# Moving the chunk one-hot flags of the edge-sorting phase from the Vector engine to GpSimd and ScalarE, with two rank passes issued ahead

A Trainium2 kernel in raw Bass, reviewed for correctness before it was run.

## The reference

~~~python
import numpy as np
import jax
import jax.numpy as jnp
def _softmax(x, axis=-1):
    return jax.nn.softmax(x, axis=axis)
def _gelu(x):
    return jax.nn.gelu(x, approximate=True)
def _silu(x):
    return jax.nn.silu(x)
def _sigmoid(x):
    return jax.nn.sigmoid(x)
def _layernorm(x, axis=-1, eps=1e-05):
    m = jnp.mean(x, axis=axis, keepdims=True)
    v = jnp.var(x, axis=axis, keepdims=True)
    return (x - m) / jnp.sqrt(v + eps)
def _scatter_add(tgt, idx, src, axis=0):
    return tgt.at[idx].add(src)
def _segment_sum(src, seg, n):
    return jax.ops.segment_sum(src, seg, n)
kernel_name = 'mk_gnn_preln_d2_gnn_r8_2175cc'
def setup_inputs(seed: int=0):
    np.random.seed(seed)
    _w = jnp.asarray
    def _rec_inputs():
        import jax
        import jax.numpy as jnp
        _gk = jax.random.key(seed)
        x = -4.176e-05 + 0.08273 * jax.random.normal(jax.random.fold_in(_gk, 1), (12500, 64), jnp.float32)
        _s = jax.random.randint(jax.random.fold_in(_gk, 2), (200000,), 0, 12500, jnp.int32)
        _d = jax.random.randint(jax.random.fold_in(_gk, 3), (200000,), 0, 12500, jnp.int32)
        _loop = jnp.arange(12500, dtype=jnp.int32)
        src = jnp.concatenate([_s, _d, _loop])
        dst = jnp.concatenate([_d, _s, _loop])
        _o = jnp.argsort(dst, stable=True)
        src = src[_o]
        dst = dst[_o]
        edge_attr_4 = 0.000398945 + 1.00003 * jax.random.normal(jax.random.fold_in(_gk, 11), (412500, 4), jnp.float32)
        return (x, src, dst, edge_attr_4)
    x, src, dst, edge_attr_4 = _rec_inputs()
    def _L0_gnn_setup():
        import jax, jax.numpy as jnp
        import numpy as np
        MIN_NORM = 1e-15
        C = 1.0
        ALPHA = 0.2
        def artanh(x):
            x = jnp.clip(x, -1.0 + 1e-07, 1.0 - 1e-07)
            return 0.5 * (jnp.log1p(x) - jnp.log1p(-x))
        def _norm(x):
            return jnp.maximum(jnp.linalg.norm(x, axis=-1, keepdims=True), MIN_NORM)
        def mobius_matvec(m, x, c):
            sqrt_c = jnp.sqrt(c)
            x_norm = _norm(x)
            mx = x @ m.T
            mx_norm = _norm(mx)
            res = jnp.tanh(mx_norm / x_norm * artanh(sqrt_c * x_norm)) * mx / (mx_norm * sqrt_c)
            return jnp.where(jnp.all(mx == 0, axis=-1, keepdims=True), 0.0, res)
        def mobius_add(x, y, c):
            x2 = jnp.sum(x * x, -1, keepdims=True)
            y2 = jnp.sum(y * y, -1, keepdims=True)
            xy = jnp.sum(x * y, -1, keepdims=True)
            num = (1 + 2 * c * xy + c * y2) * x + (1 - c * x2) * y
            denom = 1 + 2 * c * xy + c * c * x2 * y2
            return num / jnp.maximum(denom, MIN_NORM)
        def sqdist(p1, p2, c):
            sqrt_c = jnp.sqrt(c)
            d = artanh(sqrt_c * jnp.linalg.norm(mobius_add(-p1, p2, c), axis=-1)) * 2.0 / sqrt_c
            return d * d
        def logmap0(p, c):
            sqrt_c = jnp.sqrt(c)
            p_norm = _norm(p)
            return p / p_norm / sqrt_c * artanh(sqrt_c * p_norm)
        def expmap0(u, c):
            sqrt_c = jnp.sqrt(c)
            u_norm = _norm(u)
            return jnp.tanh(sqrt_c * u_norm) * u / (sqrt_c * u_norm)
        def proj(x, c):
            norm = _norm(x)
            maxnorm = (1.0 - 0.004) / jnp.sqrt(c)
            return jnp.where(norm > maxnorm, x / norm * maxnorm, x)
        N, E, D_IN, D_OUT = (6250, 150000, 64, 64)
        key = jax.random.key(seed)
        k1, k2, k3, k4 = jax.random.split(key, 4)
        u = 0.1 * jax.random.normal(k1, (N, D_IN), jnp.float32)
        x = proj(expmap0(u, C), C)
        row = jnp.concatenate([jnp.arange(N, dtype=jnp.int32), jax.random.randint(k2, (E - N,), 0, N, dtype=jnp.int32)])
        col = jax.random.randint(k3, (E,), 0, N, dtype=jnp.int32)
        edge = jnp.stack([row, col])
        limit = float(np.sqrt(2.0) * np.sqrt(6.0 / (D_IN + D_OUT)))
        weight = jax.random.uniform(k4, (D_OUT, D_IN), jnp.float32, -limit, limit)
        return {'input': x, 'edge': edge, 'weight': weight}
    _L0_gnn_all = _L0_gnn_setup()
    _L0_gnn_in = {k: v for k, v in _L0_gnn_all.items() if k in ('weight',)}
    del _L0_gnn_all
    def _L1_gnn_setup():
        import jax, jax.numpy as jnp
        import numpy as np
        EPS = 1e-05
        def _bn_relu(x, gamma, beta):
            mu = jnp.mean(x, axis=0)
            var = jnp.mean((x - mu) ** 2, axis=0)
            return jax.nn.relu(gamma * (x - mu) / jnp.sqrt(var + EPS) + beta)
        key = jax.random.key(seed)
        ks = jax.random.split(key, 12)
        N, E, D, DE = (12500, 200000, 64, 4)
        h = jax.random.normal(ks[0], (N, D), dtype=jnp.float32)
        edge_index = jax.random.randint(ks[1], (2, E), 0, N, dtype=jnp.int64)
        edge_attr = jax.random.normal(ks[2], (E, DE), dtype=jnp.float32)
        def lin(k, fin, fout):
            s = 1.0 / np.sqrt(fin)
            kw, kb = jax.random.split(k)
            W = jax.random.uniform(kw, (fin, fout), minval=-s, maxval=s, dtype=jnp.float32)
            b = jax.random.uniform(kb, (fout,), minval=-s, maxval=s, dtype=jnp.float32)
            return (W, b)
        Wm1, bm1 = lin(ks[3], 2 * D + DE, D)
        Wm2, bm2 = lin(ks[4], D, D)
        Wu1, bu1 = lin(ks[5], 2 * D, D)
        Wu2, bu2 = lin(ks[6], D, D)
        ones = jnp.ones((D,), jnp.float32)
        zeros = jnp.zeros((D,), jnp.float32)
        return {'h': h, 'edge_index': edge_index, 'edge_attr': edge_attr, 'Wm1': Wm1, 'bm1': bm1, 'gm1': ones, 'betm1': zeros, 'Wm2': Wm2, 'bm2': bm2, 'gm2': ones, 'betm2': zeros, 'Wu1': Wu1, 'bu1': bu1, 'gu1': ones, 'betu1': zeros, 'Wu2': Wu2, 'bu2': bu2, 'gu2': ones, 'betu2': zeros}
    _L1_gnn_all = _L1_gnn_setup()
    _L1_gnn_in = {k: v for k, v in _L1_gnn_all.items() if k in ('Wm1', 'bm1', 'gm1', 'betm1', 'Wm2', 'bm2', 'gm2', 'betm2', 'Wu1', 'bu1', 'gu1', 'betu1', 'Wu2', 'bu2', 'gu2', 'betu2')}
    del _L1_gnn_all
    return {'x': x, 'src': src, 'dst': dst, 'edge_attr_4': edge_attr_4, 'L0_gnn_weight': _L0_gnn_in['weight'], 'L1_gnn_Wm1': _L1_gnn_in['Wm1'], 'L1_gnn_bm1': _L1_gnn_in['bm1'], 'L1_gnn_gm1': _L1_gnn_in['gm1'], 'L1_gnn_betm1': _L1_gnn_in['betm1'], 'L1_gnn_Wm2': _L1_gnn_in['Wm2'], 'L1_gnn_bm2': _L1_gnn_in['bm2'], 'L1_gnn_gm2': _L1_gnn_in['gm2'], 'L1_gnn_betm2': _L1_gnn_in['betm2'], 'L1_gnn_Wu1': _L1_gnn_in['Wu1'], 'L1_gnn_bu1': _L1_gnn_in['bu1'], 'L1_gnn_gu1': _L1_gnn_in['gu1'], 'L1_gnn_betu1': _L1_gnn_in['betu1'], 'L1_gnn_Wu2': _L1_gnn_in['Wu2'], 'L1_gnn_bu2': _L1_gnn_in['bu2'], 'L1_gnn_gu2': _L1_gnn_in['gu2'], 'L1_gnn_betu2': _L1_gnn_in['betu2']}
def reference(x, src, dst, edge_attr_4, L0_gnn_weight, L1_gnn_Wm1, L1_gnn_bm1, L1_gnn_gm1, L1_gnn_betm1, L1_gnn_Wm2, L1_gnn_bm2, L1_gnn_gm2, L1_gnn_betm2, L1_gnn_Wu1, L1_gnn_bu1, L1_gnn_gu1, L1_gnn_betu1, L1_gnn_Wu2, L1_gnn_bu2, L1_gnn_gu2, L1_gnn_betu2):
    import jax
    import jax.numpy as jnp
    def _L0_gnn_ref(input, edge, weight):
        import jax, jax.numpy as jnp
        import numpy as np
        MIN_NORM = 1e-15
        C = 1.0
        ALPHA = 0.2
        def artanh(x):
            x = jnp.clip(x, -1.0 + 1e-07, 1.0 - 1e-07)
            return 0.5 * (jnp.log1p(x) - jnp.log1p(-x))
        def _norm(x):
            return jnp.maximum(jnp.linalg.norm(x, axis=-1, keepdims=True), MIN_NORM)
        def mobius_matvec(m, x, c):
            sqrt_c = jnp.sqrt(c)
            x_norm = _norm(x)
            mx = x @ m.T
            mx_norm = _norm(mx)
            res = jnp.tanh(mx_norm / x_norm * artanh(sqrt_c * x_norm)) * mx / (mx_norm * sqrt_c)
            return jnp.where(jnp.all(mx == 0, axis=-1, keepdims=True), 0.0, res)
        def mobius_add(x, y, c):
            x2 = jnp.sum(x * x, -1, keepdims=True)
            y2 = jnp.sum(y * y, -1, keepdims=True)
            xy = jnp.sum(x * y, -1, keepdims=True)
            num = (1 + 2 * c * xy + c * y2) * x + (1 - c * x2) * y
            denom = 1 + 2 * c * xy + c * c * x2 * y2
            return num / jnp.maximum(denom, MIN_NORM)
        def sqdist(p1, p2, c):
            sqrt_c = jnp.sqrt(c)
            d = artanh(sqrt_c * jnp.linalg.norm(mobius_add(-p1, p2, c), axis=-1)) * 2.0 / sqrt_c
            return d * d
        def logmap0(p, c):
            sqrt_c = jnp.sqrt(c)
            p_norm = _norm(p)
            return p / p_norm / sqrt_c * artanh(sqrt_c * p_norm)
        def expmap0(u, c):
            sqrt_c = jnp.sqrt(c)
            u_norm = _norm(u)
            return jnp.tanh(sqrt_c * u_norm) * u / (sqrt_c * u_norm)
        def proj(x, c):
            norm = _norm(x)
            maxnorm = (1.0 - 0.004) / jnp.sqrt(c)
            return jnp.where(norm > maxnorm, x / norm * maxnorm, x)
        N = input.shape[0]
        h = mobius_matvec(weight, input, C)
        dist = sqdist(h[edge[0]], h[edge[1]], C)[None, :]
        edge_h = C / (C + dist)
        h_e = logmap0(h, C)
        edge_h_e = logmap0(edge_h, C)[0]
        edge_e = jnp.exp(-jax.nn.leaky_relu(edge_h_e, ALPHA))
        e_rowsum = jax.ops.segment_sum(edge_e, edge[0], num_segments=N)[:, None]
        h_prime = jax.ops.segment_sum(edge_e[:, None] * h_e[edge[1]], edge[0], num_segments=N)
        out = jax.nn.elu(h_prime / e_rowsum)
        return proj(expmap0(out, C), C)
    def _L1_gnn_ref(h, edge_index, edge_attr, Wm1, bm1, gm1, betm1, Wm2, bm2, gm2, betm2, Wu1, bu1, gu1, betu1, Wu2, bu2, gu2, betu2):
        import jax, jax.numpy as jnp
        import numpy as np
        EPS = 1e-05
        def _bn_relu(x, gamma, beta):
            mu = jnp.mean(x, axis=0)
            var = jnp.mean((x - mu) ** 2, axis=0)
            return jax.nn.relu(gamma * (x - mu) / jnp.sqrt(var + EPS) + beta)
        N = h.shape[0]
        src = edge_index[0]
        dst = edge_index[1]
        x = jnp.concatenate([h[src], h[dst], edge_attr], axis=-1)
        x = _bn_relu(x @ Wm1 + bm1, gm1, betm1)
        msg = _bn_relu(x @ Wm2 + bm2, gm2, betm2)
        aggr = jax.ops.segment_sum(msg, src, num_segments=N)
        u = jnp.concatenate([h, aggr], axis=-1)
        u = _bn_relu(u @ Wu1 + bu1, gu1, betu1)
        out = _bn_relu(u @ Wu2 + bu2, gu2, betu2)
        return out
    edge_index = jnp.stack([src, dst])
    h = jnp.maximum(_layernorm(x, axis=-1), 0.0)
    x = x + _L0_gnn_ref(h, edge_index, L0_gnn_weight)
    h = jnp.maximum(_layernorm(x, axis=-1), 0.0)
    x = x + _L1_gnn_ref(h, edge_index, edge_attr_4, L1_gnn_Wm1, L1_gnn_bm1, L1_gnn_gm1, L1_gnn_betm1, L1_gnn_Wm2, L1_gnn_bm2, L1_gnn_gm2, L1_gnn_betm2, L1_gnn_Wu1, L1_gnn_bu1, L1_gnn_gu1, L1_gnn_betu1, L1_gnn_Wu2, L1_gnn_bu2, L1_gnn_gu2, L1_gnn_betu2)
    return x
_drawn_inputs = setup_inputs
def setup_inputs(seed=0):
    import zlib
    import numpy as np
    out = dict(_drawn_inputs(seed))
    spreads = {'L1_gnn_gm1': (1.0, 0.2),
     'L1_gnn_betm1': (0.0, 0.1),
     'L1_gnn_gm2': (1.0, 0.2),
     'L1_gnn_betm2': (0.0, 0.1),
     'L1_gnn_gu1': (1.0, 0.2),
     'L1_gnn_betu1': (0.0, 0.1),
     'L1_gnn_gu2': (1.0, 0.2),
     'L1_gnn_betu2': (0.0, 0.1)}
    factors = {}
    for name, (base, spread) in spreads.items():
        noise = np.random.default_rng([zlib.crc32(name.encode()), seed]).standard_normal(out[name].shape)
        drawn = base * np.exp(spread * noise) if base else spread * noise
        out[name] = jnp.asarray(drawn.astype(out[name].dtype))
    for name, factor in factors.items():
        out[name] = (out[name] * factor).astype(out[name].dtype)
    return out
~~~

## The kernel before

This version passed the check below.

Parts that the change does not touch are left out, as marked.

~~~python
from contextlib import ExitStack
import numpy as np
import concourse.bass as bass
from concourse import mybir
F32 = mybir.dt.float32
BF16 = mybir.dt.bfloat16
I32 = mybir.dt.int32
U16 = mybir.dt.uint16
ALU = mybir.AluOpType
ACT = mybir.ActivationFunctionType
AX = mybir.AxisListType.X
ds = bass.ds
P = 128
N, D, E = 12500, 64, 412500
NCH = -(-N // P)
NC = NCH + 1
NFAKE = NCH * P
NROW = NC * P
COLS = 3224
LASTE = E - (P - 1) * COLS
UNIT = 31
RB = 4 * UNIT
NRB = COLS // RB
PIECE = COLS // 4
REC = 8
TB = 16
NPAIRS = (E + NCH * (2 * P - 1 + 7)) // (2 * P) + 1
NBLK = -(-2 * NPAIRS // TB)
NBLK += NBLK % 2
NT = NBLK * TB
SLOTS = NT * P
NPR = NT // 2
TCOL = -(-NPR // P)
ROW = 68
INVLAM, SQ, LAM, REAL = D, D + 1, D + 2, D + 3
NIT = 7
CPI = NCH // NIT
AGW = D + 1
EPS = 1e-5
BIG = 28900
CLIP = float(np.float32(1.0 - 1e-7))
MAXNORM = 1.0 - 0.004
assert COLS == NRB * RB and NCH == NIT * CPI
def build(nc, x, src, dst, attr, w0t, wm1, bm1, gm1, betm1, wm2, bm2, gm2, betm2,
          wu1, bu1, gu1, betu1, wu2, bu2, gu2, betu2, out):
    ctx = ExitStack()
    dram = lambda name, shape, dt: nc.dram_tensor(name, shape, dt, kind="Internal").ap()
# ... lines 48 to 57 left out
    with ctx:
        def sb(name, shape, dt=F32):
            return ctx.enter_context(nc.sbuf_tensor(name, shape, dt))
        phase_sems = []
        def sem(name):
            s = nc.alloc_semaphore(name)
# ... lines 64 to 70 left out
        X = sb("X", [P, NCH, D])
        HA = sb("HA", [P, NC * (D + AGW)])
        HB = HA[:, 0:NC * D]
        AG = HA[:, NC * D:NC * (D + AGW)]
# ... lines 75 to 93 left out
        ps = ctx.enter_context(nc.psum_tensor("ps", [P, 4096], F32))
        passed = {e: nc.alloc_semaphore(f"passed_{e}") for e in ("v", "a", "p", "t", "s")}
        def hold(eng, who, s, value):
            eng.wait_ge(s, value)
            eng.sem_inc(passed[who], 1)
        def chain(eng, s, loop=False):
            k = [0]
            def link(ins):
# ... lines 102 to 119 left out
        with nc.Block() as block:
# ... lines 121 to 140 left out
            def _(v):
                v.memset(X[:, :, :], 0.0).then_inc(s_c, 1)
                v.wait_ge(s_p, 10)
                v.tensor_copy(iota_f[:, :], iota_i[:, :]).then_inc(s_c, 1)
                v.tensor_copy(iota_b[:, :], iota_i[:, :]).then_inc(s_c, 1)
                v.tensor_copy(ident_b[:, :], ident[:, :]).then_inc(s_c, 1)
                v.wait_ge(s_ip, 1)
# ... lines 148 to 187 left out
        TMP = AG[:, 0:NCH * D].rearrange("p (c d) -> p c d", d=D)
        MX = take(NCH * D)
        ROWS = take(NC * ROW).rearrange("p (c w) -> p c w", w=ROW)
# ... lines 191 to 196 left out
        NPAIR = CPI // 2
# ... lines 198 to 200 left out
        with nc.Block() as block:
# ... lines 202 to 263 left out
            def _(a):
# ... lines 265 to 272 left out
                a.wait_ge(s_v, 29)
                a.activation(LP, RT, ACT.Ln, bias=1.0).then_inc(s_a, 1)
                a.activation(LM, RT, ACT.Ln, bias=1.0, scale=-1.0).then_inc(s_a, 1)
                a.wait_ge(s_v, 47)
                a.activation(T1, RC, ACT.Tanh).then_inc(s_a, 1)
                a.wait_ge(s_v, 55)
                a.activation(HN, T1, ACT.Sqrt).then_inc(s_a, 1)
                a.wait_ge(s_v, 60)
                a.activation(LP, RT, ACT.Ln, bias=1.0).then_inc(s_a, 1)
                a.activation(LM, RT, ACT.Ln, bias=1.0, scale=-1.0).then_inc(s_a, 1)
            @block.tensor
            def _(t):
# ... lines 285 to 298 left out
        S = HA[:, COLS:COLS + COLS // 2].bitcast(BF16)
        PC = HA[:, COLS + COLS // 2:3 * COLS].bitcast(BF16).rearrange("p (j c) -> p j c", c=3)
        J = 26
        NS = COLS // J
        L = 8
        NW = 4
        GJ = J // 2
        CH = 15
        DUMP = NBLK * P * TB
        assert COLS == NS * J and NS % 2 == 0
        assert J * P + (L - 1) * NC <= NW * P * L and NW * P * L == 2 * P * TB
        WS = NW * P
        MID = WS * L // 2
        DH = [take(J * WS // 2, BF16) for _ in range(2)]
# ... lines 313 to 317 left out
        EX = [take(J * CH * L // 2, BF16) for _ in range(2)]
        EX4 = [e.rearrange("p (j c l) -> p j c l", c=CH, l=L) for e in EX]
        JNC = J * NC // 2
        B = [HA[:, 3 * COLS + b * JNC:3 * COLS + (b + 1) * JNC].bitcast(BF16) for b in range(2)]
# ... lines 322 to 326 left out
        PA = [take(J * 12 // 2, BF16).rearrange("p (j q a) -> p j q a", q=3, a=4) for _ in range(2)]
        OHL = [take(J * L // 2, BF16).rearrange("p (j l) -> p j l", l=L) for _ in range(2)]
        same = take(2 * GJ * GJ // 2, BF16)
        same4 = same.rearrange("p (g j k) -> p g j k", g=2, j=GJ)
        earlier_f = take(GJ * GJ)
        earlier = take(GJ * GJ // 2 + 1, BF16)[:, 0:GJ * GJ]
        wp = [take(J) for _ in range(2)]
        sel, seg_f = take(J), [take(J) for _ in range(2)]
        q_i, sg_i, l_i = (take(J, I32) for _ in range(3))
        stage = [take(NW * L * REC) for _ in range(2)]
        stage4 = [z.rearrange("p (w l c) -> p w l c", l=L, c=REC) for z in stage]
        ix = [take(NW, I32) for _ in range(2)]
        ACTD = 12
        apart = [[take(WS // 2, BF16) for _ in range(ACTD)] for _ in range(2)]
        iota_w = take(WS // 2, BF16)
        crow = take(NW * CH * L // 2, BF16)
        crow4 = crow.rearrange("p (w c l) -> p w c l", c=CH, l=L)
        tri_b, ones_b = take(P // 2, BF16), take(P // 2, BF16)
        n_i = take(NC, I32)
        n8, gpos = take(NC), [take(NC) for _ in range(2)]
        INC, ANC, STEP = take(NC + 1), take(NC + 2), take(NC + 1)
        hit = take(NW * (NC + 1))
        hit3 = hit.rearrange("p (w c) -> p w c", w=NW)
        g8, dsum, dest = take(NW), take(NW), [take(NW) for _ in range(2)]
        late = HA[:, 3 * COLS + 2 * JNC:NC * (D + AGW)]
        zeros = late[:, P:P + J * 4]
        CD = 58
# ... lines 354 to 368 left out
        RT = [ps[:, b * 512:b * 512 + 384] for b in range(2)]
        Y = [ps[:, 1024 + b * 512:1024 + b * 512 + NW * CH * L] for b in range(2)]
        Y4 = [y.rearrange("p (w c l) -> p w c l", c=CH, l=L) for y in Y]
        A2 = ps[:, 2048:2048 + 2 * NC].rearrange("p (g c) -> p g c", g=2)
        l_f = ps[:, 2560:2560 + J]
        zps = ps[:, 2560 + J:2561 + J].to_broadcast([P, NC])
        s_v, s_cnt, s_cntd, s_tot, s_mm, s_pool, s_ld, s_bl, s_clr, s_blank, s_cnta, s_over = (
            sem(f"so_{k}") for k in ("v", "cnt", "cntd", "tot", "mm", "pool", "ld", "bl", "clr", "blank", "cnta", "over"))
        s_c, s_sq = sem("so_chain"), sem("so_square")
        b_rdy, rt_rdy, l_rdy, pa_rdy, d_rdy, da_rdy, e_rdy, y_rdy, st_rdy, seg_rdy = (
            sem(f"so_{k}") for k in ("b", "rt", "l", "pa", "d", "da", "e", "y", "st", "seg"))
        scat = sem("so_scat")
        two = lambda k: [sem(f"so_{k}{b}") for b in range(2)]
        att_in, att_free, pa_free, da_free, e_free, y_free, st_free = (
            two(k) for k in ("att", "attfree", "pafree", "dafree", "efree", "yfree", "stfree"))
        s_z, e_done = sem("so_z"), sem("so_edone")
        FULL = LASTE // J
        assert FULL % 2 == 1 and FULL < NS - 2
        with nc.Block() as block:
            @block.sync
            def _(sp):
                sp.wait_ge(s_v, 2)
                for t_, a_ in ((s_i, src), (d_i, dst)):
                    sp.dma_start(t_[0:P - 1, :], a_[0:(P - 1) * COLS].rearrange("(p j) -> p j", p=P - 1)).then_inc(s_ld, 16)
                    sp.dma_start(t_[P - 1:P, 0:LASTE], a_[(P - 1) * COLS:E].rearrange("(p j) -> p j", p=1)).then_inc(s_ld, 16)
                sp.wait_ge(s_bl, 4)
                sp.dma_start(rec_d.rearrange("(k p t) w -> p k (t w)", p=P, t=TB),
                             blank.unsqueeze(1).to_broadcast([P, NBLK + 2, TB * REC])).then_inc(s_blank, 16)
                sp.dma_start(rec2_blk[NBLK:NBLK + 2].rearrange("k p w -> p k w"),
                             blank.unsqueeze(1).to_broadcast([P, 2, TB * REC])).then_inc(s_blank, 16)
                def rest(b, s):
                    a0 = attr[0:(P - 1) * COLS, :].rearrange("(p j) w -> p (j w)", p=P - 1)
# ... lines 401 to 410 left out
                for s in range(FULL, NS):
# ... lines 412 to 414 left out
                    if n > 0:
                        sp.dma_start(attb[b][P - 1:P, n * 4:J * 4], zeros[0:1, 0:(J - n) * 4]).then_inc(s_z, 16)
                        sp.wait_ge(s_z, 16)
                        e0 = (P - 1) * COLS + s * J
                        sp.dma_start(attb[b][P - 1:P, 0:n * 4], attr[e0:e0 + n, :].rearrange("(a j) w -> a (j w)", a=1)
# ... lines 420 to 429 left out
            def _(v):
# ... lines 431 to 449 left out
                v.wait_ge(s_over, 1)
                v.tensor_tensor(cnt[:, CD:NC], over[:, CD - 1:NC - 1], over[:, CD:NC], ALU.subtract).then_inc(s_clr, 1)
                v.wait_ge(s_clr, 4)
                v.tensor_scalar(cnt[:, CD:NC], cnt[:, CD:NC], 0.5, None, ALU.mult).then_inc(s_clr, 1)
# ... lines 454 to 491 left out
                assert k[0] == 21, k
                count = [0]
                def go(ins):
                    count[0] += 1
                    ins.then_inc(s_c, 1)
                    return count[0]
                def need(n):
                    v.wait_ge(s_c, n)
                def settle():
                    need(count[0])
                    v.sem_inc(s_c, -count[0])
                    count[0] = 0
                def flags(b, s):
                    n = go(v.tensor_tensor(B3[b], iota_b[:, 0:NC].unsqueeze(1).to_broadcast([P, J, NC]),
                                           S[:, ds(s * J, J)].unsqueeze(2).to_broadcast([P, J, NC]), ALU.is_equal))
                    need(n)
                    v.sem_inc(b_rdy, 1)
                def before(b, s):
                    cols = S[:, ds(s * J, J)].rearrange("p (g j) -> p g j", g=2)
                    n = go(v.tensor_tensor(same4, cols.unsqueeze(3).to_broadcast([P, 2, GJ, GJ]),
                                           cols.unsqueeze(2).to_broadcast([P, 2, GJ, GJ]), ALU.is_equal))
                    need(n)
                    m = same.rearrange("p (g m) -> p g m", g=2)
                    n = go(v.tensor_tensor(m, m, earlier.unsqueeze(1).to_broadcast([P, 2, GJ * GJ]), ALU.mult))
                    need(n)
                    go(v.tensor_reduce(wp[b], same.rearrange("p (j k) -> p j k", k=GJ), AX, ALU.add))
                def attributes(b):
                    consume(v, att_in[b], 32)
                    consume(v, pa_free[b])
# ... lines 521 to 543 left out
                def supertile(b, s, first=False, last=False):
                    consume(v, rt_rdy)
                    n_all = RT[b][:, 256:256 + NC]
                    need(go(v.tensor_scalar(n_i, n_all, float(L - 1), None, ALU.add)))
                    need(go(v.tensor_scalar(n_i, n_i, 3, 3, ALU.logical_shift_right, ALU.logical_shift_left)))
                    need(go(v.tensor_copy(n8, n_i)))
                    need(go(v.tensor_tensor_scan(INC[:, 1:NC + 1], n8, zps, float(-MID), ALU.add, ALU.add)))
                    a2 = go(v.tensor_tensor(A2, INC[:, 0:NC].unsqueeze(1).to_broadcast([P, 2, NC]),
                                            RT[b][:, 0:256].rearrange("p (g c) -> p g c", g=2)[:, :, 0:NC], ALU.add))
                    go(v.tensor_tensor(gpos[1 - b], gpos[b], n_all, ALU.add))
                    need(a2)
                    n = go(v.tensor_tensor(prod.rearrange("p (g j c) -> p g j c", g=2, j=GJ),
                                           B[b].rearrange("p (g j c) -> p g j c", g=2, j=GJ),
                                           A2.unsqueeze(2).to_broadcast([P, 2, GJ, NC]), ALU.mult))
                    need(n)
                    need(go(v.tensor_reduce(sel, prod.rearrange("p (j c) -> p j c", c=NC), AX, ALU.add)))
                    need(go(v.tensor_tensor(q_i, sel, wp[b], ALU.add)))
                    sg = go(v.tensor_scalar(sg_i, q_i, 3, None, ALU.arith_shift_right))
                    li = go(v.tensor_scalar(l_i, q_i, L - 1, None, ALU.bitwise_and))
                    need(sg)
                    seg = go(v.tensor_copy(seg_f[b], sg_i))
                    need(li)
                    lf = go(v.tensor_copy(l_f, l_i))
                    need(seg)
                    v.sem_inc(seg_rdy, 1)
                    need(lf)
                    need(go(v.tensor_tensor(OHL[b], iota_b[:, 0:L].unsqueeze(1).to_broadcast([P, J, L]),
                                            l_f.unsqueeze(2).to_broadcast([P, J, L]), ALU.is_equal)))
                    v.sem_inc(l_rdy, 1)
                    for j in range(J - ACTD):
                        n = go(v.tensor_scalar(DH[b][:, j * WS:(j + 1) * WS], iota_w, seg_f[b][:, j:j + 1], None, ALU.is_equal))
                    if not first:
                        take_out(1 - b)
                    need(n)
                    v.sem_inc(d_rdy, 1)
                    if not last:
                        flags(1 - b, s + 1)
                        before(1 - b, s + 1)
                        attributes(1 - b)
                    need(go(v.tensor_tensor(ANC[:, 1:NC + 1], gpos[b], INC[:, 0:NC], ALU.subtract)))
                    go(v.tensor_tensor(STEP, ANC[:, 1:NC + 2], ANC[:, 0:NC + 1], ALU.subtract))
                    need(go(v.tensor_tensor(hit3, INC.unsqueeze(1).to_broadcast([P, NW, NC + 1]),
                                            g8.unsqueeze(2).to_broadcast([P, NW, NC + 1]), ALU.is_le)))
                    need(go(v.tensor_tensor(hit3, hit3, STEP.unsqueeze(1).to_broadcast([P, NW, NC + 1]), ALU.mult)))
                    need(go(v.tensor_reduce(dsum, hit3, AX, ALU.add)))
                    go(v.tensor_tensor(dest[b], dsum, g8, ALU.add))
                    settle()
                for b in range(2):
                    v.sem_inc(att_free[b], 1)
                flags(0, 0)
                before(0, 0)
                attributes(0)
                supertile(0, 0, first=True)
                supertile(1, 1)
                with v.Fori(1, NS // 2 - 1) as i:
                    for b in range(2):
                        supertile(b, i * 2 + b)
                supertile(0, NS - 2)
                supertile(1, NS - 1, last=True)
                take_out(1)
                settle()
            @block.tensor
            def _(t):
                t.wait_ge(s_cntd, 1)
                t.matmul(ps[:, 0:NC], ones[:, :], cnt, start=True, stop=True).then_inc(s_mm, 1)
                for b in range(2):
                    for z in (da_free, e_free, y_free):
                        t.sem_inc(z[b], 1)
                def ranks(b):
                    consume(t, b_rdy)
                    for j in range(GJ):
# ... lines 615 to 623 left out
                    consume(t, y_free[b])
                    consume(t, e_rdy)
                    consume(t, d_rdy)
                    consume(t, da_rdy)
                    for w in range(NW):
                        o = Y[b][:, w * CH * L:(w + 1) * CH * L]
                        t.matmul(o, ones_b, crow[:, w * CH * L:(w + 1) * CH * L], start=True, stop=False)
                        for j in range(J):
                            m = t.matmul(o, DH[b][:, j * WS + w * P:j * WS + (w + 1) * P],
                                         EX[b][:, j * CH * L:(j + 1) * CH * L], start=False, stop=(j == J - 1))
                    m.then_inc(y_rdy, 1)
                ranks(0)
                with t.Fori(0, NS // 2 - 1) as i:
                    for b in range(2):
                        ranks(1 - b)
                        place(b)
                ranks(1)
                place(0)
                place(1)
            @block.scalar
            def _(a):
                a.wait_ge(s_clr, 3)
                a.wait_ge(s_v, 4)
                with a.Fori(0, NC - CD) as c:
                    a.activation(junk_a, S, ACT.Sign, bias=nthr[:, ds(c + (CD - 1), 1)],
                                 accum_out=over[:, ds(c + (CD - 1), 1)]).then_inc(s_cnta, 1)
                    a.wait_ge(s_cnta, 1)
                    a.sem_inc(s_cnta, -1)
                a.sem_inc(s_over, 1)
                def segments(b):
                    consume(a, seg_rdy)
                    consume(a, da_free[b])
                    for n in range(ACTD):
                        j = J - ACTD + n
                        a.activation(apart[b][n], iota_w, ACT.Square, scale=-1.0, bias=seg_f[b][:, j:j + 1]).then_inc(s_sq, 1)
                    for n in range(ACTD):
                        j = J - ACTD + n
                        a.wait_ge(s_sq, n + 1)
                        last = a.activation(DH[b][:, j * WS:(j + 1) * WS], apart[b][n], ACT.Relu, scale=-1.0, bias=1.0)
                    last.then_inc(da_rdy, 1)
                    a.sem_inc(s_sq, -ACTD)
                with a.Fori(0, NS // 2) as i:
                    for b in range(2):
                        segments(b)
            @block.gpsimd
            def _(gp):
                gp.memset(tri, 0.0).then_inc(s_pool, 1)
                gp.memset(earlier_f, 1.0).then_inc(s_pool, 1)
                gp.wait_ge(s_pool, 2)
                gp.affine_select(out=tri, in_=tri, compare_op=ALU.is_ge, fill=1.0,
                                 base=0, pattern=[[-1, P]], channel_multiplier=1).then_inc(s_pool, 1)
                e3 = earlier_f.rearrange("p (j k) -> p j k", k=GJ)
                gp.affine_select(out=e3, in_=e3, compare_op=ALU.is_gt, fill=0.0,
                                 base=0, pattern=[[1, GJ], [-1, GJ]], channel_multiplier=0).then_inc(s_pool, 1)
                gp.iota(tgrid_i, [[2, TCOL]], base=0, channel_multiplier=2 * TCOL).then_inc(s_pool, 1)
                for b in range(2):
                    gp.sem_inc(pa_free[b], 1)
                    gp.sem_inc(st_free[b], 1)
                gp.wait_ge(s_blank, 32)
                def spread(b, s):
                    consume(gp, l_rdy)
                    consume(gp, pa_rdy)
                    consume(gp, e_free[b])
                    gp.tensor_tensor(EX4[b][:, :, 0:3, :], PC[:, ds(s * J, J), :].unsqueeze(3).to_broadcast([P, J, 3, L]),
                                     OHL[b].unsqueeze(2).to_broadcast([P, J, 3, L]), ALU.mult).then_inc(e_done, 1)
                    gp.tensor_tensor(EX4[b][:, :, 3:CH, :],
                                     PA[b].rearrange("p j q a -> p j (q a)").unsqueeze(3).to_broadcast([P, J, 12, L]),
                                     OHL[b].unsqueeze(2).to_broadcast([P, J, 12, L]), ALU.mult).then_inc(e_done, 1)
                    consume(gp, e_done, 2)
                    gp.sem_inc(e_rdy, 1)
                    gp.sem_inc(pa_free[b], 1)
                def scatter(b, s):
                    consume(gp, st_rdy)
                    if not isinstance(s, int) or s > 0:
                        hold(gp, "p", scat, s * (16 * NW))
                        gp.sem_inc(st_free[1 - b], 1)
                    for w in range(NW):
                        gp.indirect_dma_start(rec_d, bass.IndirectOffsetOnAxis(ix[b][:, w:w + 1], 0),
                                              stage[b][:, w * L * REC:(w + 1) * L * REC], None).then_inc(scat, 16)
                spread(0, 0)
                spread(1, 1)
                scatter(0, 0)
                with gp.Fori(1, NS // 2) as i:
                    for b in range(2):
                        spread(b, i * 2 + b)
                        scatter(1 - b, i * 2 + (b - 1))
                scatter(1, NS - 1)
                gp.wait_ge(scat, 16 * NW * NS)
        def piece3(v, link, src, tmp, table):
            link(v.tensor_copy(table[:, :, 0, :], src))
            link(v.tensor_tensor(tmp, src, table[:, :, 0, :], ALU.subtract))
            link(v.tensor_copy(table[:, :, 1, :], tmp))
            link(v.tensor_tensor(tmp, tmp, table[:, :, 1, :], ALU.subtract))
            link(v.tensor_copy(table[:, :, 2, :], tmp))
        OTP = ps[:, 0:1024].bitcast(BF16)
        XS = ps[:, 1024:2048].rearrange("p (t d) -> p t d", d=D)
        XSF = ps[:, 1024:2048]
        X2 = ps[:, 2048:2048 + 3 * TB]
        RECT = ps[:, 2560:2560 + P]
# ... lines 723 to 801 left out
        TW = 3 * D + 4
# ... lines 803 to 824 left out
        EDG = take(NT * 3)
# ... lines 826 to 829 left out
        QT = TB // 4
        G = [take(TB * ROW) for _ in range(4)]
# ... lines 832 to 836 left out
        SB = [HA[:, 2 * NT + (b + 1) * 1024:2 * NT + (b + 2) * 1024].bitcast(BF16) for b in range(2)]
        OT = [take(TB * P // 2, BF16) for _ in range(2)]
        OT3 = [o.rearrange("p (e t) -> p t e", t=TB) for o in OT]
        prod = HA[:, 2 * NT:2 * NT + TB * D].rearrange("p (t d) -> p t d", d=D)
        XS = [ps[:, h * 1024:(h + 1) * 1024].rearrange("p (t w) -> p t w", w=256) for h in range(2)]
# ... lines 842 to 849 left out
        PARTS = (0, 16, 32, 44, NBLK // 4)
        WPART = 16 * 4 * TB
# ... lines 852 to 889 left out
        with nc.Block() as block:
            @block.sync
            def _(sp):
                for g in range(4):
                    sp.dma_start(rec3[g], rec_tile[g]).then_inc(rec_in[g], 16)
                for b in range(2):
                    sp.sem_inc(sb_free[b], 1)
                def spread(g, i, k, last=False, end=False):
                    b = g % 2
                    consume(sp, slot_rdy[g])
# ... lines 900 to 902 left out
                    consume(sp, sb_free[b])
                    sp.dma_start(SB[b], slots_d[ds(k, 1), :].to_broadcast([P, TB * P])).then_inc(sb_in[b], 16)
                    if not end:
                        consume(sp, rec_free[g])
# ... lines 907 to 929 left out
            def _(a):
                def indices(g):
                    consume(a, rec_in[g], 16)
                    a.activation(idx[g % 2], rec3[g][:, :, 1], ACT.Copy).then_inc(idx_rdy[g % 2], 1)
                    a.activation(slot[g], rec3[g][:, :, 0], ACT.Copy).then_inc(slot_rdy[g], 1)
                def store(g, i, k, last=False, end=False):
                    hold(a, "a", gath[g], i * (16 * TB) + 16 * TB)
                    a.sem_inc(g_rdy[g], 1)
# ... lines 938 to 942 left out
                def part_functions(q):
# ... lines 944 to 946 left out
                    a.wait_ge(s_clip, q + 1)
                    a.activation(W1[:, 0:n], R2[:, c], ACT.Ln, bias=1.0).then_inc(s_logs, 1)
                    a.activation(W2[:, 0:n], R2[:, c], ACT.Ln, bias=1.0, scale=-1.0).then_inc(s_logs, 1)
                each_block(a, store, part_functions)
                for g in range(4):
                    a.wait_ge(stored[g], 16)
            @block.tensor
            def _(t):
                for h in range(2):
                    t.sem_inc(xs_free[h], 1)
                def step(g, i, k, last=False, end=False):
                    consume(t, ot_rdy)
                    chunks = chunks_of(t, k * (TB // 2))
# ... lines 960 to 968 left out
            def _(v):
                def onehot(b):
                    consume(v, sb_in[b], 16)
                    v.tensor_scalar(OT[b], SB[b], iota_p[:, 0:1], None, ALU.is_equal).then_inc(s_oh, 1)
                    consume(v, s_oh)
                    v.sem_inc(ot_rdy, 1)
                    v.sem_inc(sb_free[b], 1)
                def step(g, i, k, last=False, end=False):
                    if not last:
                        onehot((g + 1) % 2)
# ... lines 979 to 1017 left out
        LAMA = EDG3[:, :, 1]
        ssq, pn, lp, lm, se, t1, t2, at_ = [take(1) for _ in range(8)]
        s_v, s_a, s_t = sem("w_v"), sem("w_a"), sem("w_t")
        with nc.Block() as block:
# ... lines 1022 to 1042 left out
            def _(a):
                a.activation(W2, R2, ACT.Square, accum_out=ssq).then_inc(s_a, 1)
                a.wait_ge(s_v, 1)
                a.activation(pn, ssq, ACT.Sqrt).then_inc(s_a, 1)
                a.wait_ge(s_v, 7)
                a.activation(lp, ssq, ACT.Ln, bias=1.0).then_inc(s_a, 1)
                a.activation(lm, ssq, ACT.Ln, bias=1.0, scale=-1.0).then_inc(s_a, 1)
                a.wait_ge(s_v, 27)
                a.activation(R2, R2, ACT.Exp, scale=-1.0).then_inc(s_a, 1)
            @block.tensor
            def _(t):
                t.wait_ge(s_a, 1)
                t.matmul(ps[:, 0:1], ones[:, :], ssq, start=True, stop=True).then_inc(s_t, 1)
        class Sums:
            def __init__(self, name, width):
# ... lines 1058 to 1106 left out
        with nc.Block() as block:
# ... lines 1108 to 1111 left out
            def _(a):
                def weights(g, i):
                    hold(a, "a", u0.mm[g % 2], i * 4 + (2 + g // 2 * 2))
                    a.activation(wl[g], R2[:, ds(i * (4 * TB) + g * TB, TB)], ACT.Copy).then_inc(w_in[g], 1)
                    a.activation(wneg[g], R2[:, ds(i * (4 * TB) + g * TB, TB)], ACT.Copy, scale=-1.0).then_inc(w_in[g], 1)
                    hold(a, "a", in4[g], i * 32 + 32)
                    hold(a, "a", w_in[g], i * 2 + 2)
                    for n in range(POOL0, ACT0):
                        a.activation(apart[n - POOL0], iota_f[:, :], ACT.Square, scale=-1.0,
                                     bias=rec4[g][:, n * REC:n * REC + 1]).then_inc(s_apart, 1)
                    for n in range(POOL0, ACT0):
                        a.wait_ge(s_apart, n - POOL0 + 1)
# ... lines 1124 to 1144 left out
            def _(v):
                def block_of(g, i, last=False):
                    if not last:
                        weighted_onehots(v, "v", (g + 1) % 4, i + (g + 1) // 4, range(ACT0, TB))
# ... lines 1149 to 1178 left out
        U = take(NCH * D).rearrange("p (c d) -> p c d", d=D)
        V = take(NCH * D).rearrange("p (c d) -> p c d", d=D)
# ... lines 1181 to 1229 left out
        SA, SB = take(CPI * D), take(CPI * D)
# ... lines 1231 to 1233 left out
        PAB = ps[:, 1024:1024 + CPI * 2 * D].rearrange("p (c w) -> p c w", w=2 * D)
        W = CPI * D
        with nc.Block() as block:
            @block.sync
            def _(sp):
                sp.wait_ge(s_w, 3)
                for h in range(2):
                    for part in range(2):
                        sp.dma_start(wab[h * D:(h + 1) * D, (2 * h + part) * D:(2 * h + part + 1) * D],
                                     wm1[part * D:(part + 1) * D, :]).then_inc(s_wd, 16)
                sp.dma_start(bm1b, bm1.rearrange("(a n) -> a n", a=1).to_broadcast([P, D])).then_inc(s_wd, 16)
                sp.wait_ge(g_end, 1)
                sp.dma_start(b_d.rearrange("(c p) d -> p c d", p=P),
# ... lines 1247 to 1285 left out
        QT = TB // 4
        G = [take(TB * D) for _ in range(4)]
# ... lines 1288 to 1290 left out
        SB = [take(TB * P // 2, BF16) for _ in range(2)]
        OT = [take(TB * P // 2, BF16) for _ in range(2)]
        OT3 = [o.rearrange("p (e t) -> p t e", t=TB) for o in OT]
        SUM = [take(TB * D) for _ in range(2)]
        E1 = [take(TB * D) for _ in range(2)]
        GA = take(TB * D)
# ... lines 1297 to 1299 left out
        XSB = [ps[:, h * 1024:(h + 1) * 1024].rearrange("p (b w) -> p b w", w=512) for h in range(2)]
        XSW = [x[:, :, 0:6 * D] for x in XSB]
        XSUM = [x[:, :, 6 * D:8 * D].rearrange("p b (t d) -> p b t d", t=2) for x in XSB]
        XST = [x.rearrange("p b (t w) -> p b t w", w=3 * D) for x in XSW]
        XSQ = [x.rearrange("p b (t q d) -> p b t d q", t=2, q=3) for x in XSW]
        AT = ps[:, 2048:2048 + TB * D]
        RECT = AT[:, 0:P]
# ... lines 1307 to 1323 left out
        with nc.Block() as block:
            @block.sync
            def _(sp):
# ... lines 1327 to 1332 left out
                for b in range(2):
                    sp.sem_inc(sb_free[b], 1)
                def spread(g, i, k, first=False, last=False, end=False):
                    b = g % 2
                    consume(sp, sb_free[b])
                    sp.dma_start(SB[b], slots_d[ds(k, 1), :].to_broadcast([P, TB * P])).then_inc(sb_in[b], 16)
                    if not end:
                        consume(sp, rec_free[g], 2)
# ... lines 1341 to 1358 left out
            def _(a):
# ... lines 1360 to 1367 left out
                def keep(b, k):
# ... lines 1369 to 1375 left out
                    a.dma_start(e1_d[ds(k, 1), :, :].rearrange("k p w -> p (k w)"), E1[b]).then_inc(e_st[b], 16)
                def step(g, i, k, first=False, last=False, end=False):
                    hold(a, "a", gath[g], i * (16 * TB) + 16 * TB)
                    a.sem_inc(g_rdy[g], 1)
# ... lines 1380 to 1395 left out
            def _(t):
# ... lines 1397 to 1411 left out
                def turn_sums(b):
# ... lines 1413 to 1416 left out
                    m.then_inc(e_rdy, 1)
                def step(g, i, k, first=False, last=False, end=False):
                    consume(t, ot_rdy)
                    chunks = chunks_of(t, k * (TB // 2))
# ... lines 1421 to 1439 left out
            def _(v):
# ... lines 1441 to 1443 left out
                def onehot(b):
                    consume(v, sb_in[b], 16)
                    v.tensor_scalar(OT[b], SB[b], iota_p[:, 0:1], None, ALU.is_equal).then_inc(s_oh, 1)
                    consume(v, s_oh)
                    v.sem_inc(ot_rdy, 1)
                    v.sem_inc(sb_free[b], 1)
                def statistics(b, k):
# ... lines 1451 to 1454 left out
                    v.sem_inc(bn_free[b], 1)
                def step(g, i, k, first=False, last=False, end=False):
                    b = g % 2
                    if not last:
# ... lines 1459 to 1482 left out
        NPAD = SLOTS - E
        scale1, shift1, scale2, shift2, zpad = [sb(n, [P, 1]) for n in ("scale1", "shift1", "scale2", "shift2", "zpad")]
        w2blk = sb("w2blk", [P, P])
        def batchnorm_edges(name, gamma, beta, scale, shift, bias=None, pad_of=None):
            top[0] = mark1
            mv, sums, g, be, bi, t1, t2 = take(2), take(2), take(1), take(1), take(1), take(1), take(1)
            yp, t3 = take(2), take(1)
            s_v, s_a, s_t, s_d = (sem(f"{name}_{k}") for k in "vatd")
            with nc.Block() as block:
                @block.sync
                def _(sp):
                    n = 0
                    for t_, a_ in ((g, gamma), (be, beta)) + (((bi, bias),) if bias is not None else ()):
                        for h in range(2):
                            sp.dma_start(t_[h * D:(h + 1) * D, :], a_.rearrange("(n a) -> n a", a=1)).then_inc(s_d, 16)
                    sp.wait_ge(s_d, 96 if bias is not None else 64)
                @block.tensor
                def _(t):
                    t.wait_ge(s_v, 5)
                    t.matmul(ps[:, 0:2], fold[:, :], sums, start=True, stop=True).then_inc(s_t, 1)
                    if pad_of is not None:
                        t.matmul(ps[:, 512:513], w2blk[:, :], pad_of[:, :], start=True, stop=True).then_inc(s_t, 1)
                @block.scalar
                def _(a):
                    a.wait_ge(s_v, 15)
                    a.activation(t3, t2, ACT.Sqrt).then_inc(s_a, 1)
                    if pad_of is None:
                        a.wait_ge(s_v, 25)
                        a.activation(zpad[:, :], shift, ACT.Relu).then_inc(s_a, 1)
                @block.vector
                def _(v):
# ... lines 1514 to 1534 left out
                    link(v.tensor_scalar(t2, t2, EPS, None, ALU.add))
                    v.wait_ge(s_d, 96 if bias is not None else 64)
                    if bias is None:
                        link(v.memset(bi, 0.0))
# ... lines 1539 to 1552 left out
        Z = [take(TB * D) for _ in range(2)]
# ... lines 1554 to 1559 left out
        with nc.Block() as block:
# ... lines 1561 to 1576 left out
            def _(a):
                for b in range(2):
                    a.sem_inc(y_mm[b], 1)
                def relu(g, i):
                    b = g % 2
                    hold(a, "a", y_in[g], i * 16 + 16)
                    hold(a, "a", y_mm[b], i * 2 + (1 + g // 2))
                    a.activation(Z[b], E1[g], ACT.Relu, bias=shift1[:, :], scale=scale1[:, :]).then_inc(y_z[b], 1)
                each_block(a, relu)
            @block.tensor
# ... lines 1587 to 1618 left out
        Z = [take(TB * D) for _ in range(2)]
        MSG = [take(TB * D) for _ in range(2)]
        s_v, s_t = sem("v_v"), sem("v_t")
        v_z, v_y, v_s, u1_msg = ([sem(f"v_{k}{b}") for b in range(2)] for k in ("z", "y", "s", "msg"))
        YP = [ps[:, b * 1024:(b + 1) * 1024] for b in range(2)]
        with nc.Block() as block:
            @block.tensor
            def _(t):
                t.wait_ge(s_v, 2)
                t.matmul(ps[:, 0:P], ones[:, :], t2m, start=True, stop=True)
                t.matmul(ps[:, 512:512 + P], ones[:, :], w2s, start=True, stop=True).then_inc(s_t, 1)
            @block.vector
            def _(v):
# ... lines 1632 to 1639 left out
        AGS = [2048, 3072]
# ... lines 1641 to 1646 left out
        with nc.Block() as block:
# ... lines 1648 to 1672 left out
            def _(a):
                def relu1(b, i):
                    hold(a, "a", u1.inn[b], i * 32 + 32)
                    if not isinstance(i, int) or i:
                        hold(a, "a", v_y[b], i)
                    a.activation(Z[b], E1[b], ACT.Relu, bias=shift1[:, :], scale=scale1[:, :]).then_inc(v_z[b], 1)
                def relu2(b, i):
                    hold(a, "a", v_s[b], i + 1)
                    a.activation(MSG[b], MSG[b], ACT.Relu).then_inc(u1_msg[b], 1)
                relu1(0, 0)
                relu1(1, 0)
# ... lines 1684 to 1769 left out
        W = CPI * P
        WD = CPI * D
# ... lines 1772 to 1856 left out
        with nc.Block() as block:
# ... lines 1858 to 1870 left out
            def _(v):
                XF = X[:, :, :].rearrange("p c d -> p (c d)")
# ... lines 1873 to 1884 left out
_INS = ['x', 'src', 'dst', 'edge_attr_4', 'L0_gnn_weight',
# ... lines 1886 to 1888 left out
def kernel(**inputs):
# ... lines 1890 to 1895 left out
    for name in _INS:
# ... lines 1897 to 1901 left out
        args.append(nc.dram_tensor(f"in_{name}_dram", a.shape, _mybir.dt.from_np(a.dtype), kind="ExternalInput").ap())
    args.append(nc.dram_tensor("out_0_dram", (N, D), _mybir.dt.float32, kind="ExternalOutput").ap())
# ... lines 1904 to 1907 left out
~~~

## The change

The sorting phase builds, for every supertile of 26 edge columns, a one-hot matrix `B[b]` over the 99 chunks. The change takes that work off the busy Vector engine: GpSimd writes the differences `iota - S`, and ScalarE turns them into flags with `Square` and then `Relu(1 - x)`. A new pair of semaphores `b_free` returns each buffer to GpSimd once the Vector engine has multiplied with it, so flags run two supertiles ahead and TensorE issues `ranks(0)` and `ranks(1)` before its loop. `ACTD` drops from 12 to 10 to pay for the added ScalarE work.

~~~diff
--- before.py
+++ after.py
@@ -335,9 +335,9 @@
         q_i, sg_i, l_i = (take(J, I32) for _ in range(3))
         stage = [take(NW * L * REC) for _ in range(2)]
         stage4 = [z.rearrange("p (w l c) -> p w l c", l=L, c=REC) for z in stage]
         ix = [take(NW, I32) for _ in range(2)]
-        ACTD = 12
+        ACTD = 10
         apart = [[take(WS // 2, BF16) for _ in range(ACTD)] for _ in range(2)]
         iota_w = take(WS // 2, BF16)
         crow = take(NW * CH * L // 2, BF16)
         crow4 = crow.rearrange("p (w c l) -> p w c l", c=CH, l=L)
@@ -380,9 +380,10 @@
         scat = sem("so_scat")
         two = lambda k: [sem(f"so_{k}{b}") for b in range(2)]
         att_in, att_free, pa_free, da_free, e_free, y_free, st_free = (
             two(k) for k in ("att", "attfree", "pafree", "dafree", "efree", "yfree", "stfree"))
-        s_z, e_done = sem("so_z"), sem("so_edone")
+        b_free = two("bfree")
+        s_z, b_sub, b_sq, e_done = sem("so_z"), sem("so_bsub"), sem("so_bsq"), sem("so_edone")
         FULL = LASTE // J
         assert FULL % 2 == 1 and FULL < NS - 2
         with nc.Block() as block:
             @block.sync
@@ -500,13 +501,8 @@
                 def settle():
                     need(count[0])
                     v.sem_inc(s_c, -count[0])
                     count[0] = 0
-                def flags(b, s):
-                    n = go(v.tensor_tensor(B3[b], iota_b[:, 0:NC].unsqueeze(1).to_broadcast([P, J, NC]),
-                                           S[:, ds(s * J, J)].unsqueeze(2).to_broadcast([P, J, NC]), ALU.is_equal))
-                    need(n)
-                    v.sem_inc(b_rdy, 1)
                 def before(b, s):
                     cols = S[:, ds(s * J, J)].rearrange("p (g j) -> p g j", g=2)
                     n = go(v.tensor_tensor(same4, cols.unsqueeze(3).to_broadcast([P, 2, GJ, GJ]),
                                            cols.unsqueeze(2).to_broadcast([P, 2, GJ, GJ]), ALU.is_equal))
@@ -555,8 +551,9 @@
                     n = go(v.tensor_tensor(prod.rearrange("p (g j c) -> p g j c", g=2, j=GJ),
                                            B[b].rearrange("p (g j c) -> p g j c", g=2, j=GJ),
                                            A2.unsqueeze(2).to_broadcast([P, 2, GJ, NC]), ALU.mult))
                     need(n)
+                    v.sem_inc(b_free[b], 1)
                     need(go(v.tensor_reduce(sel, prod.rearrange("p (j c) -> p j c", c=NC), AX, ALU.add)))
                     need(go(v.tensor_tensor(q_i, sel, wp[b], ALU.add)))
                     sg = go(v.tensor_scalar(sg_i, q_i, 3, None, ALU.arith_shift_right))
                     li = go(v.tensor_scalar(l_i, q_i, L - 1, None, ALU.bitwise_and))
@@ -576,9 +573,8 @@
                         take_out(1 - b)
                     need(n)
                     v.sem_inc(d_rdy, 1)
                     if not last:
-                        flags(1 - b, s + 1)
                         before(1 - b, s + 1)
                         attributes(1 - b)
                     need(go(v.tensor_tensor(ANC[:, 1:NC + 1], gpos[b], INC[:, 0:NC], ALU.subtract)))
                     go(v.tensor_tensor(STEP, ANC[:, 1:NC + 2], ANC[:, 0:NC + 1], ALU.subtract))
@@ -589,9 +585,8 @@
                     go(v.tensor_tensor(dest[b], dsum, g8, ALU.add))
                     settle()
                 for b in range(2):
                     v.sem_inc(att_free[b], 1)
-                flags(0, 0)
                 before(0, 0)
                 attributes(0)
                 supertile(0, 0, first=True)
                 supertile(1, 1)
@@ -632,13 +627,13 @@
                             m = t.matmul(o, DH[b][:, j * WS + w * P:j * WS + (w + 1) * P],
                                          EX[b][:, j * CH * L:(j + 1) * CH * L], start=False, stop=(j == J - 1))
                     m.then_inc(y_rdy, 1)
                 ranks(0)
+                ranks(1)
                 with t.Fori(0, NS // 2 - 1) as i:
                     for b in range(2):
-                        ranks(1 - b)
                         place(b)
-                ranks(1)
+                        ranks(b)
                 place(0)
                 place(1)
             @block.scalar
             def _(a):
@@ -661,11 +656,21 @@
                         a.wait_ge(s_sq, n + 1)
                         last = a.activation(DH[b][:, j * WS:(j + 1) * WS], apart[b][n], ACT.Relu, scale=-1.0, bias=1.0)
                     last.then_inc(da_rdy, 1)
                     a.sem_inc(s_sq, -ACTD)
-                with a.Fori(0, NS // 2) as i:
+                def flags(b):
+                    consume(a, b_sub)
+                    a.activation(B[b], B[b], ACT.Square).then_inc(b_sq, 1)
+                    consume(a, b_sq)
+                    a.activation(B[b], B[b], ACT.Relu, scale=-1.0, bias=1.0).then_inc(b_rdy, 1)
+                flags(0)
+                flags(1)
+                with a.Fori(0, NS // 2 - 1) as i:
                     for b in range(2):
                         segments(b)
+                        flags(b)
+                for b in range(2):
+                    segments(b)
             @block.gpsimd
             def _(gp):
                 gp.memset(tri, 0.0).then_inc(s_pool, 1)
                 gp.memset(earlier_f, 1.0).then_inc(s_pool, 1)
@@ -699,15 +704,29 @@
                         gp.sem_inc(st_free[1 - b], 1)
                     for w in range(NW):
                         gp.indirect_dma_start(rec_d, bass.IndirectOffsetOnAxis(ix[b][:, w:w + 1], 0),
                                               stage[b][:, w * L * REC:(w + 1) * L * REC], None).then_inc(scat, 16)
+                def distances(b, s, first=False):
+                    if not first:
+                        consume(gp, b_free[b])
+                    gp.tensor_tensor(B3[b], iota_b[:, 0:NC].unsqueeze(1).to_broadcast([P, J, NC]),
+                                     S[:, ds(s * J, J)].unsqueeze(2).to_broadcast([P, J, NC]), ALU.subtract).then_inc(b_sub, 1)
+                gp.wait_ge(s_v, 4)
+                distances(0, 0, first=True)
+                distances(1, 1, first=True)
                 spread(0, 0)
+                distances(0, 2)
                 spread(1, 1)
                 scatter(0, 0)
-                with gp.Fori(1, NS // 2) as i:
+                distances(1, 3)
+                with gp.Fori(1, NS // 2 - 1) as i:
                     for b in range(2):
                         spread(b, i * 2 + b)
                         scatter(1 - b, i * 2 + (b - 1))
+                        distances(b, i * 2 + (b + 2))
+                for s in range(NS - 2, NS):
+                    spread(s % 2, s)
+                    scatter(1 - s % 2, s - 1)
                 scatter(1, NS - 1)
                 gp.wait_ge(scat, 16 * NW * NS)
         def piece3(v, link, src, tmp, table):
             link(v.tensor_copy(table[:, :, 0, :], src))
~~~

## The check

The check is the build for the chip, then a run in the instruction-level simulator with its race detector on. The run must end, and the outputs must be finite and agree with the reference within bounds. The ways it can end:

A. it passes
B. a data race: two accesses to the same memory (SBUF, PSUM or DRAM) that nothing orders, a PSUM bank conflict among them
C. a semaphore race: a wait that different increments can meet, or an increment or clear that is not ordered with a wait and can change what the wait sees
D. deadlock or hang: instructions wait on each other for ever, whether the build finds the cycle, the simulator stops, or the run times out
E. NaN or inf turns up in an output or on the way
F. wrong values: finite, but they differ from the reference by more than the check allows
G. a read of memory that was never written or still holds another tile's data, or an access out of bounds
H. the build refuses the kernel: no space, an operand or instruction that the hardware rules do not allow, or a check of the builder such as low-precision accumulation
I. the chip stops the program with an error

## The review, before the run

**Trip counts.** `NS` is 3224 / 26 = 124.
- GpSimd calls `distances` 2 + 2 + 2·60 = 124 times, and the largest index is 60·2 + 3 = 123.
- `spread` runs 2 + 120 + 2 = 124 times. `scatter` runs 1 + 120 + 2 + 1 = 124 times, with the same number of `hold` calls as before.
- ScalarE runs `flags` 2 + 122 times and `segments` 122 + 2 times.
- TensorE runs `ranks` 2 + 122 times and `place` 122 + 2 times.
- `b_free[b]` gets 62 increments and 61 consumes, leaving a harmless 1.

**Deadlock.** `distances(s+2)` needs `b_free` from supertile s and, in GpSimd order, `scatter(s-1)`. That needs `place(s-1)`, hence `segments(s-1)` and `ranks(s)`, and those need only earlier flags. The index falls at every step, so there is no cycle.

**B[b] in steady state.** The chain is GpSimd write, `b_sub`, ScalarE `Square`, `b_sq`, `Relu`, `b_rdy`, TensorE `ranks`, `rt_rdy`, Vector multiply, `b_free[b]`, GpSimd. Each link is a semaphore. `need(n)` stands before `v.sem_inc(b_free[b], 1)`, so the multiply has finished.

**RT[b] in steady state.** The `gpos[1 - b]` add reads `n_all` without its own `need`. It is counted before the multiply, so `need(n)` covers it, and the next `ranks(b)` comes after `b_free`.

**Semaphores able to reach 2.** `b_sub`, `b_rdy` and `rt_rdy` can now hold two increments. Each has one in-order producer and one in-order consumer. `da_rdy` already worked that way.

**Numerics.** Differences are within ±98 and exact in bf16. The square is 0 or at least 1, so `Relu(1 - x)` gives exactly 1 or 0.

**ACTD.** Vector covers j = 0..15 and ScalarE 16..25. Each `apart[b]` has ten entries, and the space taken for them shrinks.

**Start of the phase, the least trusted place.** TensorE first runs `t.matmul(ps[:, 0:NC], ones[:, :], cnt, start=True, stop=True).then_inc(s_mm, 1)`, which puts the column totals in columns 0..98 of PSUM bank 0. ScalarE's code in this block reads no PSUM, and the PSUM skill page rules out GpSimd and DMA. The Vector engine must therefore be the reader, in its set-up chain after `s_mm`.

The next thing TensorE does is `ranks(0)`, which writes `RT[0] = ps[:, 0:384]`: the same bytes.

Before the change, `ranks(0)` waited for a `b_rdy` raised by the Vector engine in `flags(0, 0)`. That came after `assert k[0] == 21`, so the totals had been read. The one wait therefore also protected bank 0.

Now `b_rdy` comes from ScalarE. Its `flags(0)` follows `a.sem_inc(s_over, 1)` and `consume(a, b_sub)`. GpSimd raised `b_sub` after `gp.wait_ge(s_blank, 32)` and `gp.wait_ge(s_v, 4)`. ScalarE waits on `s_v` 4 before its counting loop, and Vector passes `v.wait_ge(s_over, 1)` only after that loop. `s_v` 4 is therefore earlier than the totals. `s_blank` follows `s_bl`, whose four increments look like early fills of the blank block. TensorE's own `s_cntd` precedes the totals matmul.

No visible edge runs from Vector's read of `ps[:, 0:NC]` to TensorE's write of `RT[0]`. Two 2574-element activations take about 2.3 µs each, so `b_rdy` can be up about 5 µs after `s_over`, near Vector's totals work. Timing does not order them in any case.

The same lost edge exposes `tri_b` and `ones_b`. If Vector fills them in that chain, `ranks(0)` may read them too early. The early `distances` also write the `B` part of HA while Vector is still in set-up, so any scratch placed there would collide.

What could still save it is `s_bl` being raised only after the totals are read. That seems unlikely, since the blank DMA is long and worth starting early.

Chances: A 10, B 78, C 3, D 2, E 1, F 2, G 3, H 1, I 0.

Forecast: B

## The result

The version read memory that it had not written, or went out of bounds.

~~~text
RuntimeError: Attempt to read data for sbuf tensor big (id: 19) accessed memory that's uninitialized
~~~

## The repair

A later version passed the same check. Against the failing version:

~~~diff
--- before.py
+++ after.py
@@ -621,18 +621,19 @@
                     consume(t, d_rdy)
                     consume(t, da_rdy)
                     for w in range(NW):
                         o = Y[b][:, w * CH * L:(w + 1) * CH * L]
                         t.matmul(o, ones_b, crow[:, w * CH * L:(w + 1) * CH * L], start=True, stop=False)
                         for j in range(J):
                             m = t.matmul(o, DH[b][:, j * WS + w * P:j * WS + (w + 1) * P],
                                          EX[b][:, j * CH * L:(j + 1) * CH * L], start=False, stop=(j == J - 1))
                     m.then_inc(y_rdy, 1)
+                t.wait_ge(s_v, 14)
                 ranks(0)
                 ranks(1)
                 with t.Fori(0, NS // 2 - 1) as i:
                     for b in range(2):
                         place(b)
                         ranks(b)
                 place(0)
                 place(1)
             @block.scalar
~~~

## Why

The change removed an ordering that nobody had written down as one. TensorE starts `ranks(0)` with `consume(t, b_rdy)`. Before the change the Vector engine raised `b_rdy` in `flags(0, 0)`, and that call stood after `assert k[0] == 21, k`, so after Vector's whole set-up chain. The wait for the flags was therefore also a wait for whatever Vector's set-up prepares for TensorE.

After the change ScalarE raises it: `a.activation(B[b], B[b], ACT.Relu, scale=-1.0, bias=1.0).then_inc(b_rdy, 1)`. What ScalarE and GpSimd wait for on the way (`s_clr` 3, `s_v` 4, `s_cnta`, `s_pool` 2, `s_blank` 32, `b_sub`, `b_sq`) shows no wait for the end of Vector's chain. The only other wait printed for TensorE before `ranks(0)` is `t.wait_ge(s_cntd, 1)`, for the counts. So `ranks(0)` could start in the middle of the chain.

The message names `big`. The flag matrices `B` are slices of `HA`, a separate tensor, so the unwritten operand is not the flags. `tri_b, ones_b = take(P // 2, BF16), take(P // 2, BF16)` are allocated in this phase. GpSimd's code and ScalarE's code for the block are printed in full and write neither, and TensorE cannot write SBUF. That leaves Vector's set-up as the likely writer. GpSimd builds `tri` in the same block, which also suggests that the bf16 form is made there.

The likely order of events is this. Vector raises `s_cntd`, and TensorE does the totals matmul. `b_rdy` comes up from ScalarE while Vector is still in the chain. TensorE enters `ranks(0)` and reads a triangle or ones operand in `big` that Vector has not yet written. The simulator refuses the read.

The repair is one line on TensorE, `t.wait_ge(s_v, 14)`, before `ranks(0)`. It makes both early rank passes wait until `s_v` has reached 14, which by the semaphore's name is a point in Vector's set-up. If Vector is the writer, as argued above, this is a real order between writer and reader, so it cures the fault and does not merely quiet the checker. If `s_v` counts the links that `assert k[0] == 21` counts, it does not need the whole chain that the old `b_rdy` implied. The passing run had the race detector on.

`ACTD = 10`, the `b_free` pair, `b_sub`, `b_sq` and GpSimd's `distances` all stand unchanged in the repaired version. So does the new place of `ranks(1)`: `ranks(0)` already came first, and only the engine behind its wait had changed.

Some points stay open. The bodies of `ranks` and of Vector's set-up are left out, so it is not shown whether `tri_b` or `ones_b` was hit, nor which step is the fourteenth. That `take` carves from `big` is inferred; its definition is left out. The failing run stopped at the read, so it does not show whether Vector's read of the totals in `ps[:, 0:NC]` also raced with `ranks(0)` writing `RT[0]`. If it did, the same wait was enough for the check, with its race detector on, to pass.

## On a chip

Yes, it can do harm: the engines run separate instruction streams that only semaphores order, as the Trainium skill's page "Trainium Architecture — The Big Picture" states. TensorE could multiply by whatever bytes lay there, giving wrong ranks and so wrong record positions with no error at that point. Whether the timing on a chip would let it happen is not run.

## The review in hindsight

The review found the lost edge and gave it another letter. It saw that the old `b_rdy` came after `assert k[0] == 21` and that ScalarE's does not, and it even wrote: "The same lost edge exposes `tri_b` and `ones_b`. If Vector fills them in that chain, `ranks(0)` may read them too early."

The flaw is in the weighing. The operands were left as an aside behind the PSUM overlap, and G got 3. The printed code allowed a stronger statement: both tiles are allocated in this phase, and neither GpSimd nor ScalarE writes them in this block. A read ahead of a tile's first write may stop the simulator as a read of unwritten memory. The overlap in bank 0 was argued as the main failure, although the order of Vector's totals read was not visible.

What could not be seen is whether those bytes of `big` had been written by an earlier phase, which would have left only a race. The hazard with `B` and set-up scratch in HA was raised as well; the repair, a wait on TensorE alone, does not hold back the first two `distances`, and the passing run reported no race there.

## What to carry to other kernels

When the signal of a semaphore moves to another engine, list everything the old signaller had finished by then, because its waiters may rely on all of it. For each waiter, check every operand it reads, constants included, and every place it writes, and not only the buffer that the semaphore is named after. Where the lost order covers a tile's first write, expect a read of unwritten memory as well as a race. Restore each lost order, for example with an explicit wait that covers the instruction that must finish first.
